# A change to a kernel

A Trainium2 kernel in raw Bass. Each change is traced through the code before it is run; then its result is given, and at the end why.

## The inputs

From the reference program:

~~~python
kernel_name = 'mk_gnn_resnorm_d2_gnn_r8_a479c0'
~~~

The reference program's inputs, by name, type and shape:

~~~text
x: float32 [1024, 768]
src: int32 [16384]
dst: int32 [16384]
L0_gnn_W1: float32 [768, 6144]
L0_gnn_a_src1: float32 [8, 768]
L0_gnn_a_dst1: float32 [8, 768]
L0_gnn_b1: float32 [6144]
L0_gnn_W2: float32 [6144, 768]
L0_gnn_a_src2: float32 [1, 768]
L0_gnn_a_dst2: float32 [1, 768]
L0_gnn_b2: float32 [768]
L1_gnn_W1: float32 [768, 768]
L1_gnn_b1: float32 [768]
L1_gnn_W2: float32 [768, 768]
L1_gnn_b2: float32 [768]
~~~

## The kernel

This version passes the check below. Parts that the changes do not touch are left out, as marked.

~~~python
import concourse.bass as bass
from concourse import mybir
from contextlib import ExitStack
F32 = mybir.dt.float32
F32R = mybir.dt.float32r
BF16 = mybir.dt.bfloat16
F16 = mybir.dt.float16
I16 = mybir.dt.int16
I32 = mybir.dt.int32
ALU = mybir.AluOpType
ACT = mybir.ActivationFunctionType
AX = mybir.AxisListType
P = 128
N = 1024
NB = N // P
D = 768
FB = D // P
HC = D // 2
H = 8
# ... lines 20 to 22 left out
HNB = HALF // P
# ... lines 24 to 36 left out
def gnn_resnorm(nc, x, src, dst, gat_w1, gat_a_src1, gat_a_dst1, gat_b1, gat_w2, gat_a_src2, gat_a_dst2, gat_b2,
# ... lines 38 to 40 left out
    def sem(name):
        held.append(nc.alloc_semaphore(name=f"{name}_{stage[0]}"))
        return held[-1]
# ... lines 44 to 48 left out
    with ctx:
        place = [SBUF_FROM]
        def sb(name, shape, dt, at=place):
            size = 2 if dt in (BF16, F16, I16) else 4
            for n in shape[1:]:
                size *= n
            t = nc.alloc_sbuf_tensor_at(name, shape, dt, offset=at[0])
            at[0] += -(-size // 32) * 32
            assert at[0] <= SBUF_TO, (name, at[0])
            return t
        countT = sb("countT", [P, NB, N], I16)
        ident = sb("ident", [P, P], F32)
        ones = sb("ones", [P, P], F32)
# ... lines 62 to 67 left out
        many_i = sb("many_i", [1, 8], I32)
        dinv = sb("dinv", [P, NB], F32)
# ... lines 70 to 74 left out
        banks = [ctx.enter_context(nc.psum_tensor(f"bank{i}", [P, 512], F32)) for i in range(8)]
        logits_d = nc.dram_tensor("logits_scratch", [2 * H, N], F32, kind="Internal").ap()
        expo_d = nc.dram_tensor("expo_scratch", [2 * HNB, P], F32, kind="Internal").ap()
        dinv_d = nc.dram_tensor("dinv_scratch", [NB, P], F32, kind="Internal").ap()
        mask_d = nc.dram_tensor("mask_scratch", [P, NB * N], BF16, kind="Internal").ap()
        h2_d = nc.dram_tensor("h2_scratch", [N, D], F32, kind="Internal").ap()
        x1_d = nc.dram_tensor("x1_scratch", [N, D], F32, kind="Internal").ap()
# ... lines 82 to 85 left out
        at = [FREE]
# ... lines 87 to 98 left out
def graph_and_logits(nc, sb, sem, FREE, banks, t):
    x, countT, ident, ones, zero_r, xh, xl = t["x"], t["countT"], t["ident"], t["ones"], t["zero_r"], t["xh"], t["xl"]
    src_logit, src_logit02, dst_logit, bias1 = t["src_logit"], t["src_logit02"], t["dst_logit"], t["bias1"]
    dinv, gcn_bias1, many_i, a2_cols = t["dinv"], t["gcn_bias1"], t["many_i"], t["a2_cols"]
    logits_d, dinv_d, mask_d, gat_w1 = t["logits_d"], t["dinv_d"], t["mask_d"], t["gat_w1"]
    at = [FREE]
# ... lines 105 to 114 left out
    logitT = nc.alloc_sbuf_tensor_at("logitT", [2 * H, N], F32, offset=at[0])
    count = [sb(f"count{i}", [P, N], F32, at) for i in range(2)]
    mask = sb("mask", [P, 2, N], BF16, at)
    dinvT = nc.alloc_sbuf_tensor_at("dinvT", [NB, P], F32, offset=at[0])
# ... lines 119 to 138 left out
    many = sb("many", [P, NB + 1], F32, at)
# ... lines 140 to 152 left out
    logitT_full, logitT_done, logit_full, logit_done, logits_out = (sem(n) for n in ("logitT_full", "logitT_done", "logit_full", "logit_done", "logits_out"))
    deg_step, root_done, dinv_done, dinvT_full, dinvT_done, dinv_out = (sem(n) for n in ("deg_step", "root_done", "dinv_done", "dinvT_full", "dinvT_done", "dinv_out"))
    mask_out = [sem(f"mask_out{i}") for i in range(2)]
    many_step, many_full, many_done = sem("many_step"), sem("many_full"), sem("many_done")
# ... lines 157 to 160 left out
    with nc.Block() as block:
        @block.sync
        def _(sp):
# ... lines 164 to 168 left out
                sp.dma_start(small_in[:, i, :], t[name].rearrange("a (k p) -> (a k) p", p=P)).then_inc(small_rows_in, 16)
            sp.dma_start(small_in[:, 2, :], t["gcn_b1"].rearrange("(k p) -> k p", p=P)).then_inc(small_rows_in, 16)
            for h in range(NB + 1):
                if h < H:
                    if h >= 2:
                        sp.wait_ge(v_sum, (h - 1) * 2 * BY_VECTOR)
                        sp.wait_ge(product_sum, (h - 1) * 2 * (FB - BY_VECTOR))
                    for k, name in enumerate(("gat_a_src1", "gat_a_dst1")):
                        sp.dma_start(a_bc[:, h % 2, k, :], t[name][h, :].partition_broadcast(P)).then_inc(a_in[h % 2], 16)
                    sp.dma_start(w[h % 2][:, :, :], gat_w1[:, h * D:(h + 1) * D].rearrange("(f p) c -> p f c", p=P)).then_inc(w_in[h % 2], 16)
                if h >= 1:
                    b = h - 1
                    sp.wait_ge(mask_done, b + 1)
                    sp.dma_start(mask_d[:, b * N:(b + 1) * N], mask[:, b % 2, :]).then_inc(mask_out[b % 2], 16)
            sp.wait_ge(dinvT_done, 1)
            sp.dma_start(dinv_d, dinvT[:, :]).then_inc(dinv_out, 16)
            sp.wait_ge(logitT_done, 2)
            sp.dma_start(logits_d, logitT[:, :]).then_inc(logits_out, 16)
            for i in range(2):
                sp.wait_ge(mask_out[i], 16 * NB // 2)
            sp.wait_ge(dinv_out, 16)
            sp.wait_ge(logits_out, 16)
        @block.gpsimd
        def _(pool):
            nc.gpsimd.memset(ident[:, :], 0.0).then_inc(const_g, 1)
            nc.gpsimd.iota(node_i[:, :], pattern=[[1, N]], base=0, channel_multiplier=0).then_inc(const_g, 1)
            nc.gpsimd.iota(quad_i[:, :], pattern=[[1, ET // 4], [0, 4]], base=0, channel_multiplier=0).then_inc(const_g, 1)
            nc.gpsimd.iota(block_i[:, :], pattern=[[P, NB]], base=0, channel_multiplier=0).then_inc(const_g, 1)
            pool.wait_ge(const_g, 4)
            nc.gpsimd.affine_select(out=ident[:, :], in_=ident[:, :], compare_op=ALU.not_equal, fill=1.0, base=0,
                                    pattern=[[-1, P]], channel_multiplier=1).then_inc(const_g, 1)
            n = 0
# ... lines 201 to 210 left out
        def _(dve):
            nc.vector.memset(zero_b[:, :], 0.0).then_inc(const_v, 1)
            nc.vector.memset(ones[:, :], 1.0).then_inc(const_v, 1)
# ... lines 214 to 219 left out
            nc.vector.tensor_scalar(zero_r[:, :], ones[:, :], 0.0, None, ALU.mult).then_inc(const_v, 1)
# ... lines 221 to 276 left out
                        dve.wait_ge(hot_free[b], q * 4 + (j + 1))
                        nc.vector.tensor_scalar(hot_src[j][:, :], node_h[:, :], edgeT[:, 0, bass.ds(tile, 1)], None, ALU.is_equal)
                        nc.vector.tensor_scalar(hot_dst[j][:, :], node_h[:, b * P:(b + 1) * P], edgeT[:, 1, bass.ds(tile, 1)], None,
                                                ALU.is_equal).then_inc(hot_ready[b], 1)
                beside_block(b)
            nc.vector.tensor_tensor(deg[:, :], deg_parts[:, :, 0], deg_parts[:, :, 1], ALU.add).then_inc(deg_step, 1)
            dve.wait_ge(deg_step, 1)
            nc.vector.tensor_scalar(deg[:, :], deg[:, :], 1.0, None, ALU.add).then_inc(deg_step, 1)
            dve.wait_ge(deg_step, 2)
            nc.vector.tensor_scalar(many[:, 0:NB], deg[:, :], EXACT_COUNT, None, ALU.is_gt).then_inc(many_step, 1)
            dve.wait_ge(many_step, 1)
            nc.vector.tensor_reduce(many[:, NB:NB + 1], many[:, 0:NB], AX.X, ALU.add).then_inc(many_step, 1)
            dve.wait_ge(root_done, 1)
            nc.vector.reciprocal(dinv[:, :], deg[:, :]).then_inc(dinv_done, 1)
            dve.wait_ge(many_full, 1)
            nc.vector.tensor_copy(many_i[0:1, 0:1], banks[5][0:1, 0:1]).then_inc(many_done, 1)
            dve.wait_ge(logit_full, 1)
            nc.vector.tensor_copy(logit[:, :, :], banks[6][:, 0:NB * 2 * H].rearrange("p (b r) -> p b r", b=NB)).then_inc(logit_done, 1)
            dve.wait_ge(logit_done, 1)
            by_head = logit[:, :, :].rearrange("p b (h k) -> p k h b", k=2)
            nc.vector.tensor_copy(src_logit[:, :, :], by_head[:, 0, :, :]).then_inc(logit_done, 1)
            nc.vector.tensor_scalar(src_logit02[:, :, :], by_head[:, 0, :, :], SLOPE, None, ALU.mult).then_inc(logit_done, 1)
            nc.vector.tensor_copy(dst_logit[:, :, :], by_head[:, 1, :, :]).then_inc(logit_done, 1)
        @block.scalar
        def _(act):
            def group_out(g):
                kind, n, i = g
                bank = banks[5 + group[g] % 3]
                act.wait_ge(turned, group[g] + 1)
                if kind == "x":
                    to, frm = xT[:, n // 2, (n % 2) * 512:(n % 2 + 1) * 512], bank[:, :]
                else:
                    to, frm = countT[:, 4 * i:4 * i + 4, n * P:(n + 1) * P], bank[:, :].rearrange("p (s d) -> p s d", s=4)
                nc.scalar.copy(to, frm).then_inc(turned_out, 1)
            def sum_products(h, fs):
                for f in fs:
                    for k in range(2):
# ... lines 314 to 318 left out
            nc.scalar.copy(bias1[:, :], banks[4][:, 0:H * FB]).then_inc(cols_done, 1)
            nc.scalar.copy(a2_cols[:, :, :], banks[4][:, 256:256 + 2 * FB].rearrange("p (k c) -> p c k", k=2)).then_inc(cols_done, 1)
            nc.scalar.copy(gcn_bias1[:, :], banks[4][:, 256 + 2 * FB:256 + 3 * FB]).then_inc(cols_done, 1)
            act.wait_ge(x_in, 16)
            for b in range(NB):
                nc.scalar.copy(xh[:, b, :], xr[:, b, :]).then_inc(x_hi, 1)
                sum_products(b, range(BY_VECTOR, BY_VECTOR + 2))
                act.wait_ge(count_full, b + 1)
                if b >= 2:
                    act.wait_ge(turned, group[("count", b - 2, 1)] + 1)
                    act.wait_ge(mask_done, b - 1)
                for i in range(2):
                    nc.scalar.activation(count[b % 2][:, i * 512:(i + 1) * 512], banks[2 * (b % 2) + i][:, :], ACT.Copy,
                                         accum_out=deg_parts[:, b, i:i + 1]).then_inc(count_out, 1)
                for g in order[b]:
                    group_out(g)
                sum_products(b, range(BY_VECTOR + 2, FB))
            act.wait_ge(many_step, 2)
            nc.scalar.activation(deg[:, :], deg[:, :], ACT.Sqrt).then_inc(root_done, 1)
            act.wait_ge(dinvT_full, 1)
            nc.scalar.copy(dinvT[:, :], banks[7][0:NB, 0:P]).then_inc(dinvT_done, 1)
            for i in range(2):
                act.wait_ge(logitT_full, i + 1)
                nc.scalar.copy(logitT[:, i * 512:(i + 1) * 512], banks[i][0:2 * H, :]).then_inc(logitT_done, 1)
        @block.tensor
        def _(pe):
            pe.wait_ge(const_g, 5)
            pe.wait_ge(edge_cast, 1)
            for i in range(2):
                nc.tensor.transpose(banks[5 + i][:, 0:P], edge_f[:, i, :], ident[:, :]).then_inc(edgeT_full, 1)
            pe.wait_ge(span_done, 5)
            nc.tensor.transpose(banks[7][0:NB, 0:P], touch[:, 0, :], ident[:, :]).then_inc(span_full, 1)
            pe.wait_ge(small_rows_in, 64)
            K = H * FB
            nc.tensor.transpose(banks[4][:, 0:K], rows_in[:, :], ident[0:K, 0:K])
            for i in range(3):
                last = nc.tensor.transpose(banks[4][:, 256 + i * FB:256 + (i + 1) * FB], small_in[:, i, :], ident[0:FB, 0:FB])
            last.then_inc(cols_full, 1)
            def turn(g):
                kind, n, i = g
# ... lines 359 to 362 left out
                if kind == "x":
# ... lines 364 to 366 left out
                for j, part in enumerate(parts):
                    last = nc.tensor.transpose(bank[:, j * P:(j + 1) * P], part, ident[:, :])
# ... lines 369 to 371 left out
            for b in range(NB):
# ... lines 373 to 380 left out
                    for j in range(4):
                        pe.wait_ge(hot_ready[b], q * 4 + (j + 1))
                        for i in range(2):
                            last = nc.tensor.matmul(pair[i][:, :], hot_dst[j][:, :], hot_src[j][:, i * 512:(i + 1) * 512],
                                                    start=False, stop=False, skip_group_check=True)
                        last.then_inc(hot_free[b], 1)
                for i in range(2):
                    last = nc.tensor.matmul(pair[i][:, :], zero_b[:, 0:P], zero_b[:, :], start=False, stop=True, skip_group_check=True)
                last.then_inc(count_full, 1)
                for g in order[b]:
                    if g == ("count", b, 0):
# ... lines 392 to 400 stand in the diff
                for f in range(FB):
                    last = nc.tensor.matmul(banks[i][0:2 * H, :], v[:, f, :], xT[:, f, i * 512:(i + 1) * 512], start=(f == 0), stop=(f == FB - 1))
                last.then_inc(logitT_full, 1)
            for b in range(NB):
                if b % 4 == 0:
# ... lines 406 to 411 stand in the diff
RAW, PARTS = 3, 4
def attention_heads(nc, sb, sem, FREE, banks, t):
    countT, ident, ones, zero_r, xh, xl = t["countT"], t["ident"], t["ones"], t["zero_r"], t["xh"], t["xl"]
    src_logit, src_logit02, dst_logit, bias1 = t["src_logit"], t["src_logit02"], t["dst_logit"], t["bias1"]
    logits_d, expo_d, mask_d, h2_d = t["logits_d"], t["expo_d"], t["mask_d"], t["h2_d"]
    gat_w1, gat_w2 = t["gat_w1"], t["gat_w2"]
    at = [FREE]
    ph = sb("ph", [P, NB, HALF], F32R, at)
    pl = sb("pl", [P, NB, HALF], F32R, at)
    yh = sb("yh", [P, FB, HALF], F32R, at)
# ... lines 422 to 427 left out
    wr = sb("wr", [P, RAW, D], F32, at)
    expo_bc = sb("expo_bc", [P, 2, HALF], F32, at)
    psum_rows = sb("psum_rows", [P, HALF], F32, at)
    rden = sb("rden", [P, HALF], F32, at)
    pf = sb("pf", [P, 2, HALF], F32, at)
    e_at = at[0]
    e1 = sb("e1", [P, 2, HALF], F32, at)
    e2 = sb("e2", [P, 2, HALF], F32, at)
    r_at = at[0]
    he = sb("he", [P, 2, HALF], F32, at)
    hr = sb("hr", [P, 2, HALF], F32, at)
# ... lines 439 to 445 stand in the diff
    rows = nc.alloc_sbuf_tensor_at("rows", [P, 2, D], F32, offset=r_at)
    cols = nc.alloc_sbuf_tensor_at("cols", [P, FB, HALF], F32, offset=h_at)
    U = 2 * H
    w_in = [sem(f"w_in{i}") for i in range(RAW)]
    w_hi = sem("w_hi")
# ... lines 451 to 457 stand in the diff
    p_sum = sem("p_sum")
    den_full, den_out, rden_done = sem("den_full"), sem("den_out"), sem("rden_done")
    y_full, y_hi = sem("y_full"), sem("y_hi")
    y_out = sem("y_out")
    y_lo = sem("y_lo")
    h_out = sem("h_out")
    h_sum, h_hi = sem("h_sum"), sem("h_hi")
    h_lo = sem("h_lo")
    cols_done, rows_turned, rows_done, cols_saved = sem("cols_done"), sem("rows_turned"), sem("rows_done"), sem("cols_saved")
    rows_saved = [sem(f"rows_saved{i}") for i in range(2)]
    def units(engine, unit):
        with engine.Fori(0, H - 1) as h:
            unit(h, 0, h, (0, h + 1), False)
        unit(H - 1, 0, H - 1, (1, 0), False)
        unit(H, 1, 0, (1, 1), True)
        with engine.Fori(1, H - 1) as h:
# ... lines 474 to 480 stand in the diff
        def _(sp):
            def load_row(h):
                sp.dma_start(row_bc[:, :], logits_d[bass.ds(h * 2, 1), :].rearrange("a n -> (a n)").partition_broadcast(P)).then_inc(row_in, 16)
# ... lines 484 to 491 stand in the diff
                kind, k = STEPS[s]
                i = s % RAW
                sp.wait_ge(w_lo, u * NS + (s + 1))
                if kind == "B":
                    sp.dma_start(wr[:, i, :].rearrange("p (f c) -> p f c", f=FB),
                                 gat_w1[:, bass.ds(h * D + k * P, P)].rearrange("(f p) c -> p f c", p=P)).then_inc(w_in[i], 16)
                else:
                    sp.dma_start(wr[:, i, :], gat_w2[bass.ds(h * D + k * P, P), :]).then_inc(w_in[i], 16)
            def unit(u, half, h, following, leaving):
                if following:
                    sp.wait_ge(p_lo, u * NB + (NB + 2))
                    load_row(following[1])
                    if following[0] != half:
                        sp.wait_ge(top_sum, (u + 1) * HNB)
# ... lines 506 to 512 stand in the diff
                            sp.wait_ge(rows_done, 2 * b + 2)
                            sp.dma_start(h2_d[b * P:(b + 1) * P, :], rows[:, b % 2, :]).then_inc(rows_saved[b % 2], 16)
            load_row(0)
            load_mask(0)
            exponents_to_all(0)
            units(sp, unit)
            for i in range(2):
                sp.wait_ge(rows_saved[i], 16 * HNB // 2)
        @block.gpsimd
        def _(pool):
            def sum_rows(v):
                for i in range(1, NB):
                    pool.wait_ge(p_full, v * NB + (i + 3))
                    if i >= 2:
                        pool.wait_ge(p_sum, v * 7 + (i + 1))
                    before = pf[:, 0, :] if i == 1 else psum_rows[:, :]
                    nc.gpsimd.tensor_tensor(psum_rows[:, :], before, pf[:, i % 2, :], ALU.add).then_inc(p_sum, 1)
            def unit(u, half, h, following, leaving):
                if following:
                    pool.wait_ge(den_full, u + 1)
                    sum_rows(u + 1)
            pool.sem_inc(p_sum, 2)
            sum_rows(0)
# ... lines 536 to 544 stand in the diff
                nc.scalar.activation(e2[:, i % 2, :], expo_bc[:, 1, :], ACT.Exp, bias=src_logit02[:, bass.ds(h, 1), i]).then_inc(e_done, 1)
            def weight_high(v, i):
                act.wait_ge(p_full, v * NB + (i + 3))
                nc.scalar.copy(ph[:, i, :], pf[:, i % 2, :]).then_inc(p_hi, 1)
            def chunk_high(u, s):
                act.wait_ge(w_in[s % RAW], u * (NS // RAW * 16) + (s // RAW + 1) * 16)
                act.wait_ge(w_used, u * NS + (s + 1))
                nc.scalar.copy(wh[:, s % PARTS, :], wr[:, s % RAW, :]).then_inc(w_hi, 1)
            def unit(u, half, h, following, leaving):
                if leaving:
                    act.wait_ge(w_used, u * NS + PARTS)
                    for f in range(FB):
                        nc.scalar.copy(cols[:, f, :], banks[f][:, :]).then_inc(cols_done, 1)
                for f in range(FB):
                    if f < PARTS:
# ... lines 560 to 567 stand in the diff
                for s, (kind, k) in enumerate(STEPS):
                    if following and s < NB:
                        exponentials(u + 1, following[1], s)
                    if kind == "B":
                        act.wait_ge(w_used, u * NS + (s + 1 + PARTS))
                        if leaving and k == 0:
                            for i in range(2):
                                act.wait_ge(rows_saved[i], 16 * HNB // 2)
                        act.wait_ge(h_lo, u * FB + (k + 2))
                        b = bias1[:, bass.ds(h * FB + k, 1)]
                        nc.scalar.activation(he[:, k % 2, :], work_bank("B", k)[:, :], ACT.Exp, bias=b)
                        nc.scalar.activation(hr[:, k % 2, :], work_bank("B", k)[:, :], ACT.Relu, bias=b).then_inc(h_out, 1)
                    if following and 1 <= s < NB + 1:
                        weight_high(u + 1, s - 1)
# ... lines 582 to 588 stand in the diff
                    exponentials(0, 0, i)
                if i >= 1:
                    weight_high(0, i - 1)
            units(act, unit)
        @block.vector
        def _(dve):
            def exponents(v, half, h, ready=None):
                if ready:
                    ready()
                for c in range(HNB):
                    nc.vector.tensor_tensor_reduce(out=junk[:, c, :], in0=mask[:, c, :], in1=row_bc[:, :], scale=1.0, scalar=LOWEST,
# ... lines 600 to 602 left out
                nc.vector.tensor_tensor(top[:, :], top[:, :], ad, ALU.add).then_inc(expo_step, 1)
                dve.wait_ge(expo_step, v * 4 + 1)
                nc.vector.scalar_tensor_tensor(out=top[:, :], in0=top[:, :], scalar=SLOPE, in1=top[:, :], op0=ALU.mult, op1=ALU.max).then_inc(expo_step, 1)
                dve.wait_ge(expo_step, v * 4 + 2)
                nc.vector.tensor_tensor(expo[:, 0, :], ad, top[:, :], ALU.subtract).then_inc(expo_step, 1)
                nc.vector.scalar_tensor_tensor(out=expo[:, 1, :], in0=ad, scalar=SLOPE, in1=top[:, :], op0=ALU.mult, op1=ALU.subtract).then_inc(expo_step, 1)
# ... lines 609 to 614 left out
                nc.vector.scalar_tensor_tensor(out=pf[:, i % 2, :], in0=e1[:, i % 2, :], scalar=1.0,
                                               in1=countT[:, i, half * HALF:(half + 1) * HALF], op0=ALU.min, op1=ALU.mult).then_inc(p_full, 1)
            def weight_low(v, i):
                dve.wait_ge(p_hi, v * NB + (i + 1))
                nc.vector.tensor_tensor(pl[:, i, :], pf[:, i % 2, :], ph[:, i, :].bitcast(F32), ALU.subtract).then_inc(p_lo, 1)
            def chunk_low(u, s):
                dve.wait_ge(w_hi, u * NS + (s + 1))
                nc.vector.tensor_tensor(wl[:, s % PARTS, :], wr[:, s % RAW, :], wh[:, s % PARTS, :].bitcast(F32), ALU.subtract).then_inc(w_lo, 1)
            def unit(u, half, h, following, leaving):
                dve.wait_ge(den_full, u + 1)
                dve.wait_ge(y_out, u * FB + 1)
# ... lines 626 to 633 stand in the diff
                        chunk_low(u, 0)
# ... lines 635 to 644 stand in the diff
                            if b >= 2:
                                dve.wait_ge(rows_saved[b % 2], 16)
                            for i in range(2):
                                dve.wait_ge(rows_turned, 2 * b + i + 1)
                                nc.vector.tensor_copy(rows[:, b % 2, i * HC:(i + 1) * HC], banks[(2 * b + i) % FB][:, 0:HC]).then_inc(rows_done, 1)
                    if f < FB:
                        dve.wait_ge(y_full, u * FB + (f + 1))
                        dve.wait_ge(y_lo, u * FB + (f + 1))
                        nc.vector.tensor_tensor(yf[:, f % 2, :], work_bank("A", f)[:, :], rden[:, :], ALU.mult).then_inc(y_out, 1)
                    if 1 <= f < PARTS:
                        chunk_low(u, f)
# ... lines 656 to 658 left out
                for s, (kind, k) in enumerate(STEPS):
                    if following and s < NB:
                        weight_products(u + 1, following[0], s)
                    if kind == "B":
# ... lines 663 to 671 left out
                    if following and 1 <= s < NB + 1:
                        weight_low(u + 1, s - 1)
                    if s + PARTS < NS:
                        chunk_low(u, s + PARTS)
            dve.sem_inc(w_lo, RAW)
            dve.sem_inc(p_full, 2)
            dve.sem_inc(p_lo, 2)
            dve.sem_inc(y_lo, 2)
            dve.sem_inc(h_lo, 3)
            dve.sem_inc(y_out, 1)
            dve.wait_ge(row_in, 16)
            dve.wait_ge(mask_in, 16)
            exponents(0, 0, 0)
            for i in range(NB + 1):
                if i < NB:
                    weight_products(0, 0, i)
                if i >= 1:
                    weight_low(0, i - 1)
# ... lines 690 to 698 stand in the diff
            def close_banks():
                for f in range(FB):
                    last = nc.tensor.matmul(banks[f][:, :], zero_r[:, :], xl[:, 0, 0:HALF], start=False, stop=True, skip_group_check=True)
                return last
            def unit(u, half, h, following, leaving):
                pe.wait_ge(p_sum, u * 7 + 9)
                pe.wait_ge(h_out, u * FB + 2)
                nc.tensor.matmul(work_bank("sums")[:, :], ones[:, :], psum_rows[:, :], start=True, stop=True).then_inc(den_full, 1)
                pe.wait_ge(p_lo, u * NB + (NB + 2))
# ... lines 708 to 725 stand in the diff
                            for i in range(2):
                                n = 2 * b + i
                                if n >= FB:
                                    pe.wait_ge(rows_done, n - FB + 1)
                                for j in range(3):
                                    last = nc.tensor.transpose(banks[n % FB][:, j * P:(j + 1) * P], cols[:, 3 * i + j, b * P:(b + 1) * P], ident[:, :])
                                last.then_inc(rows_turned, 1)
                if leaving:
                    pe.wait_ge(rows_done, 2 * HNB)
                    open_banks()
                for s, (kind, k) in enumerate(STEPS):
                    i = s % PARTS
                    pe.wait_ge(w_lo, u * NS + (s + 1 + RAW))
                    if kind == "B":
                        if k == 0:
                            pe.wait_ge(y_out, u * FB + FB)
                        if k >= 2:
                            pe.wait_ge(h_out, u * FB + (k + 1))
                        for f in range(FB):
                            if k == 0:
                                pe.wait_ge(y_lo, u * FB + (f + 3))
                            fs = slice(f * P, (f + 1) * P)
                            last = split_products(nc, work_bank("B", k)[:, :], (wh[:, i, fs], wl[:, i, fs]), (yh[:, f, :], yl[:, f, :]),
                                                  f == 0, f == FB - 1)
                    else:
                        pe.wait_ge(h_lo, u * FB + (k + 4))
                        for f in range(FB):
                            fs = slice(f * P, (f + 1) * P)
                            last = split_products(nc, banks[f][:, :], (wh[:, i, fs], wl[:, i, fs]), (hh[:, k % 3, :], hl[:, k % 3, :]),
                                                  False, False, grouped=False)
                    if s == NS - 1 and following and following[0] != half:
                        last = close_banks()
# ... lines 758 to 764 stand in the diff
def normalise(nc, dve, row, stats, moments, root, n, added, step, root_done):
    dve.wait_ge(added, 2 * n + 2)
    for i in range(2):
        nc.vector.bn_stats(stats[:, i, :], row[:, i * HC:(i + 1) * HC]).then_inc(step, 1)
    dve.wait_ge(step, NORM_STEPS * n + 2)
    nc.vector.bn_aggr(moments, stats.rearrange("p i s -> p (i s)")).then_inc(step, 1)
    dve.wait_ge(step, NORM_STEPS * n + 3)
    nc.vector.tensor_scalar(root, moments[:, 1:2], LN_EPS, None, ALU.add).then_inc(step, 1)
    dve.wait_ge(root_done, n + 1)
    nc.vector.reciprocal(root, root).then_inc(step, 1)
    dve.wait_ge(step, NORM_STEPS * n + 5)
    nc.vector.tensor_scalar(row, row, moments[:, 0:1], root, ALU.subtract, ALU.mult).then_inc(step, 1)
def counts_high(nc, high, countT, half, i):
    return nc.scalar.copy(high[:, i, :], countT[:, i, half * HALF:(half + 1) * HALF])
def loops_high(nc, high, countT, ident, half, c):
    i = half * HNB + c
    return nc.vector.tensor_tensor(high[:, i, c * P:(c + 1) * P], countT[:, i, i * P:(i + 1) * P], ident[:, :], ALU.add)
def counts_low(nc, dve, low, high, countT, ident, half, number, step, done):
    for i in range(NB):
# ... lines 784 to 787 left out
        if loops:
            tile = slice(c * P, (c + 1) * P)
            dve.wait_ge(step, number * HNB + c + 1)
            nc.vector.tensor_tensor(low[:, i, tile], low[:, i, tile].bitcast(F32), ident[:, :], ALU.add).then_inc(done, 1)
def second_attention(nc, sb, sem, banks, t):
    x, countT, ident, dinv, ones, a2_cols = t["x"], t["countT"], t["ident"], t["dinv"], t["ones"], t["a2_cols"]
# ... lines 794 to 797 left out
    at = [t["counts_at"]]
# ... lines 799 to 815 left out
    expo = sb("expo2", [P, 2, NB], F32, at)
# ... lines 817 to 820 left out
    at = [t["sx_at"]]
# ... lines 822 to 848 left out
    PIECES = [(logit2[:, 0, :], row_bc[:, :], half) for half in range(2)] + \
             [(expo[:, k, :], expo_bc[:, k, :], half) for half in range(2) for k in range(2)]
    with nc.Block() as block:
# ... lines 852 to 883 left out
        def _(act):
            def row_high(b):
                nc.scalar.copy(gh[:, b, 0:D], h2[:, b, :]).then_inc(g_hi, 1)
            def spread_to_sbuf(n):
                _, to, half = PIECES[n]
                act.wait_ge(spread, n + 1)
                nc.scalar.copy(to[:, half * HALF:(half + 1) * HALF], banks[6 + n % 2][:, :]).then_inc(spread_out, 1)
# ... lines 891 to 897 left out
            for f in range(0, FB, 2):
                nc.scalar.copy(cols[:, f, :], banks[f][:, :]).then_inc(cols_s, 1)
# ... lines 900 to 904 left out
            for b in range(HNB):
                for i in range(2):
                    act.wait_ge(turned, 2 * b + i + 1)
                    nc.scalar.copy(h2[:, HNB + b, i * HC:(i + 1) * HC], banks[(2 * b + i) % FB][:, 0:HC]).then_inc(turned_out, 1)
# ... lines 909 to 914 left out
            for half in range(2):
                for i in range(NB + 1):
# ... lines 917 to 927 left out
                    if i >= 1:
                        act.wait_ge(p_full, half * NB + i)
                        nc.scalar.copy(ph[half][:, i - 1, :], pf[:, (i - 1) % 2, :]).then_inc(p_hi, 1)
            for b in range(NB):
# ... lines 932 to 934 left out
                if b < NB - LAST:
# ... lines 936 to 938 left out
                    nc.scalar.activation(sx[:, :], x1[:, b, :], ACT.Copy, scale=dinv[:, b:b + 1])
                nc.scalar.activation(sxh[:, b, :], x1[:, b, :], ACT.Copy, scale=dinv[:, b:b + 1]).then_inc(sx_hi, 1)
        @block.vector
        def _(dve):
            def diagonals(n):
# ... lines 944 to 946 left out
                for c in range(HNB):
                    b = half * HNB + c
                    nc.vector.tensor_scalar(diag[:, n % 2, c, :], ident[:, :], frm[:, b:b + 1], None, ALU.mult).then_inc(diag_done, 1)
# ... lines 950 to 966 left out
            zeros = ident[:, 0:2 * NB].rearrange("p (b c) -> p b c", c=2)
# ... lines 968 to 997 left out
            nc.vector.tensor_tensor(expo[:, 0, :], logit2[:, 1, :], top[:, :], ALU.subtract).then_inc(small, 1)
            nc.vector.scalar_tensor_tensor(out=expo[:, 1, :], in0=logit2[:, 1, :], scalar=SLOPE, in1=top[:, :], op0=ALU.mult, op1=ALU.subtract).then_inc(small, 1)
# ... lines 1000 to 1022 left out
            for c in range(HNB):
                loops_high(nc, ch, countT, ident, 0, c).then_inc(c_loops, 1)
            for b in range(NB):
# ... lines 1026 to 1028 left out
                if b >= NB - LAST:
                    dve.wait_ge(sx_hi, b + 1)
                    nc.vector.scalar_tensor_tensor(out=sxl[:, b, :], in0=x1[:, b, :], scalar=dinv[:, b:b + 1], in1=sxh[:, b, :].bitcast(F32),
                                                   op0=ALU.mult, op1=ALU.subtract).then_inc(sx_lo_v, 1)
        @block.tensor
        def _(pe):
            def spread_piece(n):
# ... lines 1036 to 1038 left out
                nc.tensor.matmul(banks[6 + n % 2][:, :], ones[:, :], diag[:, n % 2, :, :].rearrange("p c n -> p (c n)"),
# ... lines 1040 to 1055 left out
            for b in range(HNB):
                for i in range(2):
# ... lines 1058 to 1060 left out
                    for j in range(3):
                        last = nc.tensor.transpose(banks[n % FB][:, j * P:(j + 1) * P], cols[:, 3 * i + j, b * P:(b + 1) * P], ident[:, :])
# ... lines 1063 to 1085 left out
def graph_convolution(nc, sb, sem, banks, t):
    countT, ident, dinv, gcn_bias1, many_i = t["countT"], t["ident"], t["dinv"], t["gcn_bias1"], t["many_i"]
    dinv_d, x1_d, gcn_w1, gcn_w2, out = t["dinv_d"], t["x1_d"], t["gcn_w1"], t["gcn_w2"], t["out"]
    x1, xh, xl, ch, cl = t["x1"], t["sxh"], t["sxl"], t["ch"], t["cl"]
    at = [t["x1_at"]]
# ... lines 1091 to 1093 left out
    at = [t["FREE_LATE"]]
# ... lines 1095 to 1099 left out
    wr = sb("gwr", [P, RAW, D], F32, at)
# ... lines 1101 to 1111 left out
    w_in = [sem(f"gw_in{i}") for i in range(RAW)]
    w_hi, w_lo, w_used = sem("gw_hi"), sem("gw_lo"), sem("gw_used")
    c_hi, c_loops, c_step, c_lo = sem("gc_hi"), sem("gc_loops"), sem("gc_step"), sem("gc_lo")
    y_full, y_out, y_hi, y_lo = (sem(n) for n in ("gy_full", "gy_out", "gy_hi", "gy_lo"))
# ... lines 1116 to 1126 left out
    with nc.Block() as block:
        @block.sync
        def _(sp):
            for half in range(2):
                for s in range(CH):
                    g, k = half * CH + s, s % FB
                    if g >= RAW:
                        sp.wait_ge(w_lo, g - RAW + 1)
                    if s < FB:
                        sp.dma_start(wr[:, g % RAW, :].rearrange("p (f c) -> p f c", f=FB),
                                     gcn_w1[:, k * P:(k + 1) * P].rearrange("(f p) c -> p f c", p=P)).then_inc(w_in[g % RAW], 16)
                    else:
                        sp.dma_start(wr[:, g % RAW, :], gcn_w2[k * P:(k + 1) * P, :]).then_inc(w_in[g % RAW], 16)
# ... lines 1140 to 1157 left out
        def _(act):
            def chunk_high(g):
                act.wait_ge(w_in[g % RAW], 16 * (g // RAW + 1))
                if g >= PARTS:
                    act.wait_ge(w_used, g - PARTS + 1)
                nc.scalar.copy(wh[:, g % PARTS, :], wr[:, g % RAW, :]).then_inc(w_hi, 1)
            for half in range(2):
                for f in range(FB):
                    if f < PARTS:
                        chunk_high(half * CH + f)
                    act.wait_ge(y_out, half * FB + f + 1)
                    nc.scalar.copy(yh[:, f, :], yf[:, f % 2, :]).then_inc(y_hi, 1)
# ... lines 1170 to 1183 left out
                if half == 1:
                    act.wait_ge(row_done[0], HNB)
                    act.wait_ge(row_done[1], HNB)
                    for b in range(HNB):
                        nc.scalar.copy(xh[:, b, :], rows[:, b, :]).then_inc(rows_hi, 1)
                for c in range(HNB):
                    row_full(act, half, c)
                    if half == 0:
                        nc.scalar.activation(rows[:, c, 0:HC], banks[2 * c][:, 0:HC], ACT.Copy, scale=dinv[:, c:c + 1]).then_inc(row_done[0], 1)
                    else:
                        for i in range(2):
                            nc.scalar.activation(xh[:, HNB + c, i * HC:(i + 1) * HC], banks[2 * c + i][:, 0:HC], ACT.Copy,
                                                 scale=dinv[:, HNB + c:HNB + c + 1]).then_inc(rows_hi, 1)
# ... lines 1197 to 1203 left out
        def _(dve):
            def chunk_low(g):
                dve.wait_ge(w_hi, g + 1)
                nc.vector.tensor_tensor(wl[:, g % PARTS, :], wr[:, g % RAW, :], wh[:, g % PARTS, :].bitcast(F32), ALU.subtract).then_inc(w_lo, 1)
            counts_low(nc, dve, cl, ch, countT, ident, 0, 0, c_step, c_lo)
            for half in range(2):
                hs = slice(half * HALF, (half + 1) * HALF)
                for f in range(FB + 1):
                    if f < PARTS:
                        chunk_low(half * CH + f)
                    if f == 0 and half == 0:
                        dve.wait_ge(dinv_in, 16)
                    if f < FB:
# ... lines 1217 to 1220 left out
                        nc.vector.tensor_tensor(yf[:, f % 2, :], banks[f % 2][:, :], dinv_bc[:, hs], ALU.mult).then_inc(y_out, 1)
# ... lines 1222 to 1224 left out
                for k in range(FB):
                    dve.wait_ge(h_out, half * FB + k + 1)
                    nc.vector.tensor_tensor(hl[:, k, :], hf[:, k % 2, :], hh[:, k, :].bitcast(F32), ALU.subtract).then_inc(h_lo, 1)
                    if k + PARTS < CH:
                        chunk_low(half * CH + k + PARTS)
                if half == 0:
                    dve.wait_ge(c_hi, NB)
                    for c in range(HNB):
                        loops_high(nc, ch, countT, ident, 1, c).then_inc(c_loops, 1)
                    dve.wait_ge(c_loops, HNB)
                    counts_low(nc, dve, cl, ch, countT, ident, 1, 1, c_step, c_lo)
                for s in range(FB + PARTS, CH):
                    chunk_low(half * CH + s)
# ... lines 1238 to 1241 left out
                for c in range(HNB):
                    if half == 0:
                        row_full(dve, half, c)
                        nc.vector.tensor_scalar(rows[:, c, HC:D], banks[2 * c + 1][:, 0:HC], dinv[:, c:c + 1], None, ALU.mult).then_inc(row_done[1], 1)
                    else:
                        for i in range(2):
                            cs = slice(i * HC, (i + 1) * HC)
                            dve.wait_ge(rows_hi, HNB + 2 * c + i + 1)
                            nc.vector.scalar_tensor_tensor(out=xl[:, HNB + c, cs], in0=banks[2 * c + i][:, 0:HC], scalar=dinv[:, HNB + c:HNB + c + 1],
                                                           in1=xh[:, HNB + c, cs].bitcast(F32), op0=ALU.mult, op1=ALU.subtract).then_inc(rows_lo, 1)
            dve.wait_ge(c_hi, 2 * NB)
            for c in range(HNB):
                loops_high(nc, ch2, countT, ident, 0, c).then_inc(c_loops, 1)
            dve.wait_ge(c_loops, 2 * HNB)
            counts_low(nc, dve, cl2, ch2, countT, ident, 0, 2, c_step, c_lo)
            for n in range(NB):
# ... lines 1258 to 1260 left out
                for i in range(2):
                    cs = slice(i * HC, (i + 1) * HC)
                    nc.vector.scalar_tensor_tensor(out=x1[:, b, cs], in0=banks[2 * (n % 4) + i][:, 0:HC], scalar=dinv[:, b:b + 1], in1=x1[:, b, cs],
# ... lines 1264 to 1266 left out
        def _(pe):
            many = pe.value_load(many_i[0:1, 0:1], min_val=0, max_val=N * NB)
            for half in range(2):
# ... lines 1270 to 1272 left out
                for f in range(FB):
                    bank = banks[f % 2]
                    if f >= 2:
                        pe.wait_ge(y_out, half * FB + f - 1)
                    elif half:
# ... lines 1278 to 1281 left out
                    with pe.If(many > 0):
# ... lines 1283 to 1288 left out
                for k in range(FB):
# ... lines 1290 to 1293 left out
                    elif half:
# ... lines 1295 to 1302 left out
                for k in range(FB):
# ... lines 1304 to 1306 left out
                    for c in (0, 2, 3, 1) if k == 0 else range(HNB):
                        if k == 0 and c == 1:
                            pe.wait_ge(h_out, half * FB + FB)
                        elif k == 0 and half:
# ... lines 1311 to 1320 left out
            for n in range(NB):
# ... lines 1322 to 1332 left out
                for i, bank in enumerate(pair):
# ... lines 1334 to 1338 left out
                    with pe.If(many > 0):
# ... lines 1340 to 1349 left out
def kernel(**inputs):
# ... lines 1351 to 1356 left out
    for name in _INS:
        a = _np.ascontiguousarray(inputs[name])
        arrays[f"in_{name}"] = a
        args.append(nc.dram_tensor(f"in_{name}", a.shape, _mybir.dt.from_np(a.dtype), kind="ExternalInput").ap())
    out = nc.dram_tensor("out_0", (N, D), _mybir.dt.float32, kind="ExternalOutput").ap()
# ... lines 1362 to 1364 left out
~~~

## The check

Each version is built for the chip and then run in the instruction-level simulator with its race detector on. The run must end, and the outputs must be finite and agree with the reference within bounds. A version can fail by a data race, a semaphore race, a deadlock, NaN or inf, wrong values, a read of memory that it has not written, or a refusal by the build. The simulator fills memory that was never written with NaN and refuses most reads of bytes that still belong to an earlier tile.

## Change 1, to the kernel above

~~~diff
--- before.py
+++ after.py
@@ -392,9 +392,6 @@
                         pe.wait_ge(count_out, 2 * b + 2)
                     turn(g)
             pe.wait_ge(turned_out, len(group))
-            pe.wait_ge(dinv_done, 1)
-            nc.tensor.transpose(banks[7][0:NB, 0:P], dinv[:, :], ident[:, :]).then_inc(dinvT_full, 1)
-            nc.tensor.matmul(banks[5][0:1, 0:1], many[:, NB:NB + 1], ones[:, 0:1], start=True, stop=True).then_inc(many_full, 1)
             pe.wait_ge(v_sum, 2 * H * BY_VECTOR)
             pe.wait_ge(product_sum, 2 * H * (FB - BY_VECTOR))
             for i in range(2):
@@ -406,6 +403,9 @@
                     pe.wait_ge(logitT_done, b // 4 + 1)
                 last = nc.tensor.transpose(banks[6][:, b * 2 * H:(b + 1) * 2 * H], logitT[:, b * P:(b + 1) * P], ident[0:2 * H, 0:2 * H])
             last.then_inc(logit_full, 1)
+            pe.wait_ge(dinv_done, 1)
+            nc.tensor.transpose(banks[7][0:NB, 0:P], dinv[:, :], ident[:, :]).then_inc(dinvT_full, 1)
+            nc.tensor.matmul(banks[5][0:1, 0:1], many[:, NB:NB + 1], ones[:, 0:1], start=True, stop=True).then_inc(many_full, 1)
 STEPS = [("B", 0), ("B", 1)] + [s for k in range(2, FB) for s in (("C", k - 2), ("B", k))] + [("C", FB - 2), ("C", FB - 1)]
 AT = {s: n for n, s in enumerate(STEPS)}
 NS = len(STEPS)
@@ -439,7 +439,6 @@
     mask = sb("mask_half", [P, HNB, N], BF16, at)
     top = sb("top", [P, HNB], F32, at)
     expo = sb("expo", [P, 2, HNB], F32, at)
-    expoT = sb("expoT", [2 * HNB, P], F32, at)
     row_bc = nc.alloc_sbuf_tensor_at("row_bc", [P, N], F32, offset=e_at)
     yf = nc.alloc_sbuf_tensor_at("yf", [P, 2, HALF], F32, offset=e_at + 4 * N)
     junk = nc.alloc_sbuf_tensor_at("junk", [P, HNB, N], BF16, offset=r_at)
@@ -451,7 +450,7 @@
     w_lo = sem("w_lo")
     w_used = sem("w_used")
     row_in, mask_in, top_sum, expo_step = sem("row_in"), sem("mask_in"), sem("top_sum"), sem("expo_step")
-    expoT_full, expoT_out, expo_saved, expo_in = sem("expoT_full"), sem("expoT_out"), sem("expo_saved"), sem("expo_in")
+    expo_saved, expo_in = sem("expo_saved"), sem("expo_in")
     e_done, e_max, p_hi = sem("e_done"), sem("e_max"), sem("p_hi")
     p_full = sem("p_full")
     p_lo = sem("p_lo")
@@ -474,7 +473,7 @@
             unit(h + H, 1, h, (1, h + 1), False)
         unit(U - 1, 1, H - 1, None, False)
     def work_bank(kind, k=0):
-        at = {"sums": 0, "A": 1 + k + (k >= 3), "exponents": 4, "B": 8 + k}[kind]
+        at = {"sums": 0, "A": 1 + k, "B": 1 + FB + k}[kind]
         return banks[6 + at % 2]
     with nc.Block() as block:
         @block.sync
@@ -484,8 +483,8 @@
             def load_mask(half):
                 sp.dma_start(mask[:, :, :].rearrange("p b n -> p (b n)"), mask_d[:, half * HNB * N:(half + 1) * HNB * N]).then_inc(mask_in, 16)
             def exponents_to_all(v):
-                sp.wait_ge(expoT_out, v + 1)
-                sp.dma_start(expo_d, expoT[:, :]).then_inc(expo_saved, 16)
+                sp.wait_ge(expo_step, v * 4 + 4)
+                sp.dma_start(expo_d.rearrange("k p -> p k"), expo[:, :, :].rearrange("p k c -> p (k c)"), allow_slow_non_contiguous=True).then_inc(expo_saved, 16)
                 sp.wait_ge(expo_saved, v * 16 + 16)
                 sp.dma_start(expo_bc[:, :, :].rearrange("p k n -> p (k n)"), expo_d.rearrange("k p -> (k p)").partition_broadcast(P)).then_inc(expo_in, 16)
             def load_chunk(u, h, s):
@@ -506,7 +505,7 @@
                         load_mask(following[0])
                 for s in range(NS):
                     load_chunk(u, h, s)
-                    if s == 5 and following:
+                    if s == RAW and following:
                         exponents_to_all(u + 1)
                     if s == 5 and leaving:
                         for b in range(HNB):
@@ -536,9 +535,6 @@
             units(pool, unit)
         @block.scalar
         def _(act):
-            def exponents_out(v):
-                act.wait_ge(expoT_full, v + 1)
-                nc.scalar.copy(expoT[:, :], work_bank("exponents")[0:2 * HNB, 0:P]).then_inc(expoT_out, 1)
             def exponentials(v, h, i):
                 act.wait_ge(p_full, v * NB + (i + 1))
                 nc.scalar.activation(e1[:, i % 2, :], expo_bc[:, 0, :], ACT.Exp, bias=src_logit[:, bass.ds(h, 1), i])
@@ -560,8 +556,6 @@
                         chunk_high(u, f)
                     act.wait_ge(y_out, u * FB + (f + 2))
                     nc.scalar.copy(yh[:, f, :], yf[:, f % 2, :]).then_inc(y_hi, 1)
-                    if f == 2 and following:
-                        exponents_out(u + 1)
                 if following:
                     act.wait_ge(expo_in, u * 16 + 32)
                 act.wait_ge(y_lo, u * FB + (FB + 2))
@@ -582,7 +576,6 @@
                     if s + PARTS < NS:
                         chunk_high(u, s + PARTS)
             act.sem_inc(h_out, 2)
-            exponents_out(0)
             act.wait_ge(expo_in, 16)
             for i in range(NB + 1):
                 if i < NB:
@@ -626,8 +619,13 @@
                 nc.vector.tensor_scalar(rden[:, :], work_bank("sums")[:, :], DEN_EPS, None, ALU.add).then_inc(den_out, 1)
                 dve.wait_ge(den_out, u + 1)
                 nc.vector.reciprocal(rden[:, :], rden[:, :]).then_inc(rden_done, 1)
-                if following:
+                dve.wait_ge(rden_done, u + 1)
+                def prepare():
+                    if not following:
+                        chunk_low(u, 0)
+                        return
                     def ready():
+                        dve.wait_ge(expo_saved, u * 16 + 16)
                         dve.wait_ge(h_lo, u * FB + 3)
                         dve.wait_ge(expo_step, u * 4 + 4)
                         dve.wait_ge(row_in, u * 16 + 32)
@@ -635,10 +633,9 @@
                         if following[0] != half:
                             dve.wait_ge(mask_in, 32)
                     exponents(u + 1, *following, ready)
-                else:
-                    chunk_low(u, 0)
-                dve.wait_ge(rden_done, u + 1)
                 for f in range(FB + 1):
+                    if f == 1:
+                        prepare()
                     if f == 3 and leaving:
                         dve.wait_ge(top_sum, (u + 2) * HNB)
                         for b in range(HNB):
@@ -690,9 +687,6 @@
             units(dve, unit)
         @block.tensor
         def _(pe):
-            def exponents_turned(v):
-                pe.wait_ge(expo_step, v * 4 + 4)
-                nc.tensor.transpose(work_bank("exponents")[0:2 * HNB, 0:P], expo[:, :, :].rearrange("p k c -> p (k c)"), ident[:, :]).then_inc(expoT_full, 1)
             def open_banks():
                 for f in range(FB):
                     nc.tensor.matmul(banks[f][:, :], zero_r[:, :], xl[:, 0, 0:HALF], start=True, stop=False, skip_group_check=True)
@@ -708,18 +702,13 @@
                 for f in range(FB):
                     if f == 1:
                         pe.wait_ge(den_out, u + 1)
-                    elif f == 4 and following:
-                        pe.wait_ge(expoT_out, u + 2)
                     elif f >= 2:
-                        pe.wait_ge(y_out, u * FB + (f if f != 3 else f + 1))
+                        pe.wait_ge(y_out, u * FB + f)
                     fs = slice(f * P, (f + 1) * P)
                     for b in range(NB):
                         last = split_products(nc, work_bank("A", f)[:, :], (xh[:, b, fs], xl[:, b, fs]), (ph[:, b, :], pl[:, b, :]),
                                               b == 0, b == NB - 1)
                     last.then_inc(y_full, 1)
-                    if f == 2 and following:
-                        pe.wait_ge(y_out, u * FB + 3)
-                        exponents_turned(u + 1)
                     if f == 2 and leaving:
                         pe.wait_ge(cols_done, FB)
                         for b in range(HNB):
@@ -758,7 +747,6 @@
                     last.then_inc(w_used, 1)
             open_banks()
             pe.sem_inc(w_used, PARTS)
-            exponents_turned(0)
             units(pe, unit)
             close_banks()
 NORM_STEPS, NORM_ROOT = 6, 4
~~~

### Trace

1. The hunks in order.
 - PE in `graph_and_logits`: `pe.wait_ge(dinv_done, 1)`, the `dinv` transpose into `banks[7]` (`dinvT_full`) and the `many` matmul into `banks[5]` (`many_full`) move from before the logit matmuls to after the transposes of `logitT` into `banks[6]`.
 - `expoT` goes, with its semaphores `expoT_full` and `expoT_out`.
 - `work_bank`: "A" becomes `1 + k`, "B" becomes `1 + FB + k`, "exponents" goes.
 - SP: `exponents_to_all` waits on `expo_step` and stores `expo` straight to `expo_d` through a transposed DRAM pattern. It is called at `s == RAW` (3) in place of 5.
 - ACT: `exponents_out` and its calls go.
 - DVE: the `rden_done` wait moves up, the exponents move into `prepare()` at `f == 1`, and `ready` gains a wait on `expo_saved`.
 - PE: `exponents_turned` goes, and the `y_out` wait becomes uniform.

2. First hunk, PE order after the change:
 - `pe.wait_ge(turned_out, len(group))`, then `v_sum` 2*H*BY_VECTOR and `product_sum`.
 - For i = 0, 1: matmuls into `banks[i][0:2 * H, :]`, then `logitT_full` +1.
 - For b = 0..7: at b = 0 `pe.wait_ge(logitT_done, 1)`, at b = 4 `pe.wait_ge(logitT_done, 2)`, with transposes of `logitT` into `banks[6]`.
 - `logit_full` +1.
 - Only then `pe.wait_ge(dinv_done, 1)`, the transpose with `dinvT_full` +1, and the matmul with `many_full` +1.

3. Who raises `logitT_done`? Only ACT, in `nc.scalar.copy(logitT[:, i * 512:(i + 1) * 512], banks[i][0:2 * H, :]).then_inc(logitT_done, 1)`. The diff leaves the ACT stream of this block alone. Its tail reads, in order: `act.wait_ge(many_step, 2)`; Sqrt of `deg` with `root_done` +1; `act.wait_ge(dinvT_full, 1)`; copy of `banks[7][0:NB, 0:P]` to `dinvT` with `dinvT_done` +1; then for i = 0, 1 `act.wait_ge(logitT_full, i + 1)` and the copy to `logitT`.

4. Values by hand. ACT reaches its tail with `many_step` 2 and raises `root_done` to 1. DVE computes the reciprocal, `dinv_done` becomes 1, and DVE stops at `dve.wait_ge(many_full, 1)` with the semaphore at 0. ACT stops at `act.wait_ge(dinvT_full, 1)` with the semaphore at 0. PE runs both logit matmul groups, `logitT_full` = 2, and enters the transpose loop at b = 0: `pe.wait_ge(logitT_done, 1)` with the semaphore at 0.

5. Does anything else release one of them? `dinvT_full` has a single increment, on the moved transpose, which stands behind PE's own wait. `logitT_done` has a single source, behind ACT's wait on `dinvT_full`. PE waits for ACT and ACT waits for PE, so the cycle is closed. Could the ACT copies of `logitT` start past the blocked wait? The Trainium skill's PSUM page calls the ScalarE queue strict FIFO, and the blocked `wait_ge` precedes those copies in ACT's own stream, so they are not reached. Before the change `dinvT_full` was raised ahead of the logit matmuls, so ACT could always pass.

6. The streams beside them: SP sends its `mask_d` stores and then blocks at `sp.wait_ge(dinvT_done, 1)`. DVE stays at `many_full`. Pool is not part of the cycle. No loop count or input value enters: the waits are in straight line code, and `b % 4 == 0` holds on the first trip. The hang therefore occurs on every schedule.

7. Could the build refuse the kernel first? The new DMA source is `expo` [P, 2, HNB] viewed as [P, 2*HNB], with HNB = 4, so 128 x 8. The destination `expo_d` [8, 128] viewed "k p -> p k" is also 128 x 8, F32 on both sides, so there is no cast on SP. The stepped last dim is on the DRAM side and means one descriptor per element, 1024 in all, far below 65,535 per engine. The partitions of the SBUF side come from dim 0. `allow_slow_non_contiguous=True` is passed for that pattern. Removing `expoT` only shrinks SBUF use. No remaining printed line names `expoT`, `exponents_out` or `exponents_turned`. Nothing printed points to a refusal.

8. `work_bank` by hand: "sums" at 0 is `banks[6]`. "A" k = 0..5 gives at 1..6, banks 7, 6, 7, 6, 7, 6. "B" k = 0..5 gives at 7..12, banks 7, 6, 7, 6, 7, 6. The next "sums" uses bank 6 after B5, and `pe.wait_ge(h_out, u * FB + 2)` with the initial 2 covers all six earlier B outputs. A at f = 1 overwrites the sums in bank 6 after `den_out` u + 1, whose instruction is their only reader. A at f = 2 reuses bank 7 and waits `y_out` u*FB + 2, which with the initial 1 means that A0's output has been read. B0 reuses bank 7 from A4, and `y_out` u*FB + FB covers the outputs of A0 to A4. B1 reuses bank 6 from A5. Its printed waits give no own `y_out`, but B0 waits `y_lo` up to u*FB + 8, which with the initial 2 is all six; `y_lo` follows the `yf` values, so A5 has been read. This closes.

9. `expo` reuse: `exponents(u + 1)` overwrites `expo` only after `dve.wait_ge(expo_saved, u * 16 + 16)`, which is the full completion of store v = u. SP waits `expo_step` v*4 + 4 before the store, and each `exponents` call raises it four times. At `s == RAW` SP has passed `load_chunk(u, h, 3)`, which needs `w_lo` u*NS + 4. The initial 3 plus `chunk_low(u, 0)`, called from `ready`, supply it before the exponents, so no cycle shows here. With `rden_done` waited before the loop, `yf` f = 0 reads a finished `rden`.

10. Weighing: the second block's changes show no fault, and they lie behind the first block in any case. The first block holds a certain circular wait, PE at `logitT_done` and ACT at `dinvT_full`, met before any `attention_heads` instruction runs. Nothing reads wrong data before it. The forecast is that the run does not end.

Verdict before the run: it deadlocks (chance of passing: 2 in 100).

### Result

The version deadlocked.

~~~text
DeadlockException: Deadlock detected!
simulate(): machine quiescent with 35 timeline(s) still parked — deadlock:
  core 0 I-1275: parked on SemWait { wait: SyncWait { sync_type: semaphore, id: 157, ant_name: Some("many_full_0"), wait_mode: sem_ge_imm, wait_value: Some(1), wait_reg: None }, receive_overhead_ns: 7 }
  core 0 I-1520: parked on SemWait { wait: SyncWait { sync_type: semaphore, id: 151, ant_name: Some("dinvT_full_0"), wait_mode: sem_ge_imm, wait_value: Some(1), wait_reg: None }, receive_overhead_ns: 8 }
  core 0 I-169: parked on SemWait { wait: SyncWait { sync_type: semaphore, id: 152, ant_name: Some("dinvT_done_0"), wait_mode: sem_ge_imm, wait_value: Some(1), wait_reg: None }, receive_overhead_ns: 0 }
  core 0 I-2043: parked on SemWait { wait: SyncWait { sync_type: semaphore, id: 144, ant_name: Some("logitT_done_0"), wait_mode: sem_ge_imm, wait_value: Some(1), wait_reg: None }, receive_overhead_ns: 29 }
[cut]
~~~

## Trying a fix

Steps 3 to 5 found this fault. I-2043 is PE at `logitT_done_0` >= 1, I-1520 ACT at `dinvT_full_0` >= 1; I-1275 (DVE, `many_full_0`) and I-169 (SP, `dinvT_done_0`) wait behind them. The rest is cut. Repair: ACT's `dinvT` copy follows its `logitT` copies, keeping PE's new order.

~~~diff
--- before.py
+++ after.py
@@ -336,9 +336,9 @@
             act.wait_ge(many_step, 2)
             nc.scalar.activation(deg[:, :], deg[:, :], ACT.Sqrt).then_inc(root_done, 1)
-            act.wait_ge(dinvT_full, 1)
-            nc.scalar.copy(dinvT[:, :], banks[7][0:NB, 0:P]).then_inc(dinvT_done, 1)
             for i in range(2):
                 act.wait_ge(logitT_full, i + 1)
                 nc.scalar.copy(logitT[:, i * 512:(i + 1) * 512], banks[i][0:2 * H, :]).then_inc(logitT_done, 1)
+            act.wait_ge(dinvT_full, 1)
+            nc.scalar.copy(dinvT[:, :], banks[7][0:NB, 0:P]).then_inc(dinvT_done, 1)
         @block.tensor
         def _(pe):
~~~

ACT now raises `logitT_done` to 2 without `dinvT_full`, so PE finishes its transposes and releases `dinvT_full` and `many_full`; DVE and SP follow. No count changes. `logitT` shares bytes with `count[0]`, but ACT still waits for `many_step` 2 first. The main risk is a second fault in `attention_heads`, which has not yet run; its `expo_saved`, `work_bank` and `y_out` counts close by hand, though left-out lines remain. Chance of passing: 83 in 100.

The patched version passed the check.

The run confirms that the cycle is gone and that no second fault showed in the simulator; the patched version was not run on a chip. The patch cures the fault and keeps PE's new order. It gives up nothing more: with PE's new order `dinvT_full` rises only after `logitT_done` is 2, so the `dinvT` copy has to follow both `logitT` copies. SP still stores `logits_d` only after `sp.wait_ge(dinvT_done, 1)`; that order needs no mending. No run tested the other hunks alone.

## Why change 1 failed

The rule comes from the code: two waits on different engines never end when the only increment that each needs stands behind the other wait. Before the change, PE raised `dinvT_full` ahead of the logit matmuls, which protected the same ScalarE order. The Trainium skill's page on debugging hangs lists unsatisfiable semaphore waits as a cause of kernel hangs, so a chip would hang too (not run there).

The trace in hindsight. Steps 3 to 5 decided it. Step 6 also placed SP correctly, and step 4 DVE; the message shows both. The recount agrees: four `expo_step` increments per call, banks 7, 6, 7, 6, 7, 6 for "A" and for "B", `y_lo` up to u*FB + 8, and 1024 elements in the new store. Step 7's doubt about a build refusal is settled, since the program reached the simulator. In the deadlocked run PE, ACT, DVE and SP never entered the second block. The patched version contains those edits unchanged and passed, so it supports steps 8 and 9 in the simulator. HNB = 4 rests on a left-out definition of `HALF`.

To carry over. When a producer instruction is moved later on one engine's queue, list every wait it now stands behind, and check that no increment those waits need stands behind a wait for its semaphore, directly or through another engine.
